# A change to a kernel

A Trainium2 kernel in Tile for eight cores. Each change is traced through the code before it is run; then its result is given, and at the end why.

## The inputs

From the reference program:

~~~python
kernel_name = 'mk_conv_seq_d1_conv_nchw256_4bc06a'
_drawn_inputs = setup_float32
def setup_float32(seed: int = 0):
    np.random.seed(seed)
    _w = jnp.asarray
    def _rec_inputs():
        import jax
        import jax.numpy as jnp
        _gk = jax.random.key(0)
        x = 7.22e-05 + 1 * jax.random.normal(jax.random.fold_in(_gk, 1), (32, 256, 32, 32), jnp.float32)
        return x
    x = _rec_inputs()
    def _L0_conv_setup():
        import jax, jax.numpy as jnp
        import numpy as np
        T_FRAME = 8
        BN_EPS = 1e-05
        def _conv1x1(x_flat, w, b):
            return jnp.einsum('oc,ncp->nop', w, x_flat) + b[None, :, None]
        key = jax.random.key(0)
        ks = jax.random.split(key, 9)
        N, C, H, W = (32, 256, 32, 32)
        scale = 1.0 / np.sqrt(C)
        return {'x': jax.random.normal(ks[0], (N, C, H, W), dtype=jnp.float32), 'w1': jax.random.normal(ks[1], (C, C), dtype=jnp.float32) * scale, 'b1': jax.random.normal(ks[2], (C,), dtype=jnp.float32) * 0.01, 'w2': jax.random.normal(ks[3], (C, C), dtype=jnp.float32) * scale, 'b2': jax.random.normal(ks[4], (C,), dtype=jnp.float32) * 0.01, 'w0': jax.random.normal(ks[5], (C, C), dtype=jnp.float32) * scale, 'b0': jax.random.normal(ks[6], (C,), dtype=jnp.float32) * 0.01, 'gamma': jax.random.normal(ks[7], (C,), dtype=jnp.float32) * 0.1 + 1.0, 'beta': jax.random.normal(ks[8], (C,), dtype=jnp.float32) * 0.01}
    _L0_conv_all = _L0_conv_setup()
    _L0_conv_in = {k: v for k, v in _L0_conv_all.items() if k in ('w1', 'b1', 'w2', 'b2', 'w0', 'b0', 'gamma', 'beta', )}
    del _L0_conv_all
    return {
        "x": x,
        "L0_conv_w1": _L0_conv_in["w1"],
        "L0_conv_b1": _L0_conv_in["b1"],
        "L0_conv_w2": _L0_conv_in["w2"],
        "L0_conv_b2": _L0_conv_in["b2"],
        "L0_conv_w0": _L0_conv_in["w0"],
        "L0_conv_b0": _L0_conv_in["b0"],
        "L0_conv_gamma": _L0_conv_in["gamma"],
        "L0_conv_beta": _L0_conv_in["beta"],
    }
def setup_float32(seed=0):
    import zlib
    import numpy as np
    out = dict(_drawn_inputs(seed))
    spreads = {}
    factors = {'L0_conv_b1': 8.0, 'L0_conv_b2': 8.0, 'L0_conv_b0': 8.0, 'L0_conv_beta': 8.0}
    for name, (base, spread) in spreads.items():
        noise = np.random.default_rng([zlib.crc32(name.encode()), seed]).standard_normal(out[name].shape)
        drawn = base * np.exp(spread * noise) if base else spread * noise
        out[name] = jnp.asarray(drawn.astype(out[name].dtype))
    for name, factor in factors.items():
        out[name] = (out[name] * factor).astype(out[name].dtype)
    return out
def setup_inputs():
    return {k: jnp.asarray(v).astype(jnp.bfloat16) for k, v in setup_float32(0).items()}
~~~

## The kernel

This version passes the check below.

~~~python
import contextlib
from concourse import bass, mybir
from concourse.libnrt import PhysicalAddress, logical_to_physical_core_id
from concourse.kernels.custom_comms.operand import get_peer_info
from concourse.masks import make_identity
BF = mybir.dt.bfloat16
F32 = mybir.dt.float32
F32R = mybir.dt.float32r
ET = mybir.EngineType
ACT = mybir.ActivationFunctionType
ALU = mybir.AluOpType
AX = mybir.AxisListType
P = 128
T = 8
NTOT = 32 * 1024
EPS = 1e-5
GROUP = [list(range(8))]
def input_shard_spec():
    return {"x": (("core_a", "core_b"), None, None, None)}
def route(arm, r):
    there = arm.logical - arm.logical % 8 + r
    p = PhysicalAddress.from_phys(
        logical_to_physical_core_id(there, arm.node_id_4, trn_type="TRN2"), node_id=arm.node_id_4)
    return get_peer_info(arm.pa, p)
def kernel(tc, ins, outs):
    nc = tc.nc
    with contextlib.ExitStack() as es:
        es.enter_context(tc.manual_schedule(engines={ET.PE, ET.Activation, ET.DVE, ET.SP}))
        body(tc, nc, ins, outs, es)
def body(tc, nc, ins, outs, es):
    out = outs[0]
    x = ins["x"]
    xv = x.rearrange("f (c p) y z -> f p c (y z)", p=P)
    keep = es.enter_context(tc.sbuf_pool(name="keep", bufs=1))
    ps = es.enter_context(tc.psum_pool(name="ps", bufs=1))
    pr = tc.sbuf_pool(name="pr", bufs=1, side="right")
    prE = pr.__enter__()
    pss = tc.psum_pool(name="pss", bufs=1, side="right")
    psS = pss.__enter__()
    psx = [tc.psum_pool(name="ps0", bufs=1)]
    psx.append(psx[0].__enter__())
    def S_tile(name):
        return psS.tile([P, 2, 512], F32, name=name, tag="S", bufs=2)
    def S3_tile(name):
        return psx[1].tile([P, 2, 512], F32, name=name, tag="S3", bufs=1)
    def u_tile(name, dt=F32, n=512):
        return ps.tile([P, n], dt, name=name, tag="u", bufs=2)
    turn, wide = [-1], [1]
    def c_tile(name, n=512):
        turn[0] += wide[0]
        if turn[0] % 4 < 2:
            return u_tile(name, n=n)
        return psx[1].tile([P, n], F32, name=name, tag="x", bufs=2)
    pv = tc.sbuf_pool(name="pv", bufs=1)
    pve = pv.__enter__()
    p1 = tc.sbuf_pool(name="p1", bufs=1)
    p1e = p1.__enter__()
    w1 = p1e.tile([P, 2, 256], BF, name="w1")
    w2 = p1e.tile([P, 2, 256], BF, name="w2")
    nc.scalar.dma_start(out=w2[:], in_=ins["L0_conv_w2"].rearrange("(o p) c -> p o c", p=P))
    pid = nc.sync.partition_id()
    h = pid % 2
    w0 = p1e.tile([P, 2, 256], BF, name="w0")
    xin = keep.tile([P, 2, T, 1024], BF, name="xin")
    vb = keep.tile([2, P], BF, name="vb")
    vecs = keep.tile([8, P], BF, name="vecs")
    def load_half(f, other, eng, h):
        start = 512 - h * 512 if other else h * 512
        eng.dma_start(out=xin[:, :, f, other * 512:(other + 1) * 512], in_=xv[f][:, :, bass.ds(start, 512)])
    def load_x(f):
        load_half(f, 0, nc.sync, h)
        load_half(f, 1, nc.sync, h)
    def row(nm):
        return ins[nm].rearrange("(o p) -> o p", p=P)
    nc.scalar.dma_start(out=w1[:], in_=ins["L0_conv_w1"].rearrange("(o p) c -> p o c", p=P))
    load_x(0)
    nc.sync.dma_start(out=w0[:], in_=ins["L0_conv_w0"].rearrange("(o p) c -> p o c", p=P))
    nc.scalar.dma_start(out=vb[:], in_=row("L0_conv_b1"))
    for k, nm in enumerate(("L0_conv_gamma", "L0_conv_beta")):
        for two in range(2):
            nc.gpsimd.dma_start(out=vecs[4 * k:4 * k + 4, 64 * two:64 * two + 64], in_=ins[nm].rearrange("(g c) -> g c", c=64))
    w0T = keep.tile([P, 2, 256], BF, name="w0T")
    ident = keep.tile([P, P], BF, name="ident")
    make_identity(nc, ident[:])
    junk = p1e.tile([P, 512], BF, name="junk")
    nc.vector.memset(junk[:], 0.0)
    warm = S3_tile("warm")
    def warm_pe(n, cols=512):
        for _ in range(n):
            nc.tensor.matmul(warm[:, 0, 0:cols], lhsT=junk[:, 0:P], rhs=junk[:, 0:cols], start=True, stop=True)
    warm_pe(5)
    warm_pe(1, 256)
    z = keep.tile([P, 4, 4, 512], BF, name="z")
    xr = keep.tile([P, 4, 4, 512], BF, name="xr")
    stat = keep.tile([P, 4, 2, 4], F32, name="stat")
    nc.gpsimd.memset(stat[:], 0.0)
    pkt = [keep.tile([P, 4, 2], F32, name=f"pkt{g}") for g in range(4)]
    nmax = keep.tile([P, 28], F32, name="nmax")
    Lsum = keep.tile([P, 28], F32, name="Lsum")
    Rall = keep.tile([P, 28], F32, name="Rall")
    ones = keep.tile([P, 1], BF, name="ones")
    nc.gpsimd.memset(ones[:], 1.0)
    scr = keep.tile([P, 2], F32, name="scr")
    load_x(1)
    load_x(2)
    for o in range(2):
        nc.sync.dma_start_transpose(out=w0T[:, :, o * P:(o + 1) * P], in_=w0[:, o, :])
    for f, o in ((3, 0), (3, 1), (4, 0), (5, 0), (6, 0), (7, 0), (4, 1), (5, 1), (6, 1), (7, 1)):
        load_half(f, o, nc.sync, h)
    xg = x.rearrange("(i two) (g c) y z -> g two c i (y z)", two=2, c=64)
    for g in range(4):
        for two in range(2):
            nc.sync.dma_start(out=xr[64 * two:64 * two + 64, g], in_=xg[g, two][:, :, bass.ds(h * 512, 512)])
    m_sb = keep.tile([P, 2, 256], BF, name="m_sb")
    r_sb = keep.tile([P, 2], F32, name="r_sb")
    vcol = keep.tile([P, 8], F32, name="vcol")
    b1c = keep.tile([P, 2], BF, name="b1c")
    attn = [(0, 0)] + [(t - 1, t - 2) for t in range(2, T)]
    a_of = [0, 0] + list(range(1, 7))
    qs, ETs, VT = {}, {}, {}
    late = []
    def q_mm1(i, half, kh, bank, t=slice(0, 512)):
        nc.tensor.matmul(bank, lhsT=m_sb[:, kh, half * P:(half + 1) * P], rhs=xin[:, kh, attn[i][0], t],
                         start=kh == 0, stop=kh == 1)
    def q_mm(i, half, bank):
        for kh in range(2):
            q_mm1(i, half, kh, bank)
    def do_q0():
        q_tiles(0)
        ta, tb = slice(0, P), slice(P, 512)
        qa = [u_tile(f"q0a{half}", n=P)[:] for half in range(2)]
        qb = [S3_tile("q0b0")[:, 0, 0:384], S_tile("q0b1")[:, 0, 0:384]]
        q_mm1(0, 0, 0, qa[0], ta)
        q_mm1(0, 0, 0, qb[0], tb)
        q_mm1(0, 1, 0, qa[1], ta)
        q_mm1(0, 0, 1, qa[0], ta)
        q_mm1(0, 1, 1, qa[1], ta)
        q_mm1(0, 1, 0, qb[1], tb)
        q_mm1(0, 0, 1, qb[0], tb)
        q_mm1(0, 1, 1, qb[1], tb)
        for t, q in ((ta, qa), (tb, qb)):
            nc.vector.tensor_scalar(qs[0][:, 0, t], q[0], r_sb[:, 0:1], None, ALU.add)
            nc.scalar.activation(qs[0][:, 1, t], q[1], ACT.Identity, bias=r_sb[:, 1:2])
    def q_tiles(i):
        qs[i] = p1e.tile([P, 2, 512], BF, name=f"q{i}", tag="q", bufs=5)
        ETs[i] = keep.tile([P, 8, 512], BF, name=f"ET{i}")
    def q_half(i, half):
        if half == 0:
            q_tiles(i)
        bank = c_tile(f"qp{i}_{half}")
        q_mm(i, half, bank[:])
        if half:
            nc.scalar.activation(qs[i][:, half, :], bank[:], ACT.Identity, bias=r_sb[:, half:half + 1])
        else:
            nc.vector.tensor_scalar(qs[i][:, half, :], bank[:], r_sb[:, half:half + 1], None, ALU.add)
    def do_q(i, banks, on_act=False):
        q_tiles(i)
        for half in range(2):
            q_mm(i, half, banks[half])
        if on_act:
            nc.scalar.activation(qs[i][:, 0, :], banks[0], ACT.Identity, bias=r_sb[:, 0:1])
        else:
            nc.vector.tensor_scalar(qs[i][:, 0, :], banks[0], r_sb[:, 0:1], None, ALU.add)
        nc.scalar.activation(qs[i][:, 1, :], banks[1], ACT.Identity, bias=r_sb[:, 1:2])
    def flush():
        while late:
            late.pop(0)()
    def do_S(i, tb, tile=S_tile, between=None):
        f2 = attn[i][1]
        sp = tile(f"sp{i}_{tb}")
        k = i * 4 + tb
        for kh in range(2):
            for n in range(2):
                nc.tensor.matmul(sp[:, n, :], lhsT=qs[i][:, kh, tb * P:(tb + 1) * P],
                                 rhs=xin[:, kh, f2, n * 512:(n + 1) * 512], start=kh == 0, stop=kh == 1)
        nc.vector.tensor_reduce(nmax[:, k:k + 1], sp[:], AX.XY, ALU.max, negate=True)
        if between:
            between()
        flush()
        E = prE.tile([P, 1024], BF, name=f"E{i}_{tb}", tag="E", bufs=12)
        nc.scalar.activation(E[:], sp[:].rearrange("p n t -> p (n t)"), ACT.Exp, bias=nmax[:, k:k + 1],
                             accum_out=Lsum[:, k:k + 1])
        def norm():
            if k < 10 and k % 2 == 0:
                waiting.append(scale)
                return
            n = k - len(waiting)
            nc.vector.reciprocal(Rall[:, n:k + 1], Lsum[:, n:k + 1])
            while waiting:
                waiting.pop(0)()
            scale()
        def scale():
            if k < 26:
                nc.gpsimd.tensor_scalar(E[:], E[:], Rall[:, k:k + 1], 1.0, ALU.mult, ALU.mult)
            else:
                nc.vector.tensor_scalar(E[:], E[:], Rall[:, k:k + 1], None, ALU.mult)
            def transpose():
                nc.sync.dma_start_transpose(out=ETs[i][:, :, tb * P:(tb + 1) * P], in_=E[:])
            if held is None or k < 4:
                transpose()
            else:
                held.append(transpose)
        late.append(norm)
    held, waiting = [], []
    for f in range(T):
        VT[0, f] = (pve if f < T - 2 else keep).tile([P, 8, P], BF, name=f"VT0_{f}")
    def V_part(hf, f, kh, bank):
        if kh == 0 and hf:
            VT[1, f] = ptail.tile([P, 8, P], BF, name=f"VT1_{f}")
        for j in range(4):
            t = slice((kh * 4 + j) * P, (kh * 4 + j + 1) * P)
            for c in range(2):
                nc.tensor.matmul(bank[:, j * P:(j + 1) * P], lhsT=xin[:, c, f, t],
                                 rhs=w0T[:, c, hf * P:(hf + 1) * P], start=c == 0, stop=c == 1)
        def evac(act=kh == 1):
            dst = VT[hf, f][:, kh * 4:(kh + 1) * 4, :].rearrange("p j o -> p (j o)")
            if act:
                nc.scalar.copy(dst, bank)
            else:
                nc.vector.tensor_copy(dst, bank)
        return evac
    zps = {}
    def z_mm(g, i, bank, js, t=slice(0, 512)):
        c = slice(g % 2 * 64, g % 2 * 64 + 64)
        for j in js:
            for two in range(2):
                f = 2 * i + two
                nc.tensor.matmul(bank[64 * two:64 * two + 64], lhsT=VT[g // 2, f][:, j, c], rhs=ETs[a_of[f]][:, j, t],
                                 start=j == 0, stop=j == 7, tile_position=(0, 64 * two))
    def z_stats(g, i, bank):
        sq = keep.tile([P, 512], BF, name=f"sq{g}_{i}", tag="sq", bufs=1)
        nc.vector.tensor_scalar(z[:, g, i], bank, 1.0, None, ALU.mult, ALU.add, accum_out=stat[:, g, 0, i:i + 1])
        nc.scalar.activation(sq[:], bank, ACT.Square, scale=NTOT ** 0.5, accum_out=stat[:, g, 1, i:i + 1])
    def z_pair(g, i):
        bank = c_tile(f"z{g}_{i}")[:]
        z_mm(g, i, bank, range(8))
        return lambda: z_stats(g, i, bank)
    rows = [slice(0, 256), slice(256, 384), slice(384, 512)]
    def z_last(g):
        for th, t in enumerate(rows):
            bank = c_tile(f"zl{g}_{th}", n=t.stop - t.start)[:]
            z_mm(g, 3, bank, range(8), t)
            k = [pkt[g][:, 1 + th, i:i + 1] for i in range(2)]
            sq = keep.tile([P, t.stop - t.start], BF, name=f"sql{g}_{th}", tag="sql", bufs=2)
            nc.scalar.activation(sq[:], bank, ACT.Square, scale=NTOT ** 0.5, accum_out=k[1])
            nc.vector.tensor_scalar(z[:, g, 3, t], bank, 1.0, None, ALU.mult, ALU.add, accum_out=k[0])
            if th == 0:
                for i in range(2):
                    nc.vector.tensor_reduce(pkt[g][:, 0, i:i + 1], stat[:, g, i, 0:3], AX.X, ALU.add)
        return nc.vector.tensor_copy(scr[:, 1:2], pkt[g][:, len(rows), 0:1])
    first = {}
    def prep_first(g):
        first[g] = keep.tile([P, 512], BF, name=f"zg{g}", tag="zg", bufs=1)
        nc.vector.tensor_scalar(first[g][:], z[:, g, 0], vcol[:, g:g + 1], None, ALU.mult)
    def add_beta(g, eng):
        eng.tensor_scalar(xr[:, g], xr[:, g], vcol[:, 4 + g:5 + g], 1.0, ALU.add, ALU.mult)
    vp = u_tile("vp", BF, 1024)
    nc.tensor.transpose(vp[:, 0:2], vb[:], ident[0:2, 0:2])
    nc.vector.tensor_copy(b1c[:], vp[:, 0:2])
    mp = [S_tile(f"mp{mh}") for mh in range(2)]
    for mh in range(2):
        for oh in range(2):
            nc.tensor.matmul(mp[mh][:, 0, 0:256], lhsT=w1[:, oh, mh * P:(mh + 1) * P], rhs=w2[:, oh, :],
                             start=oh == 0, stop=oh == 1)
    nc.vector.tensor_scalar(m_sb[:, 0, 0:P], mp[0][:, 0, 0:P], 1.0 / 16, None, ALU.mult)
    nc.scalar.activation(m_sb[:, 1, :], mp[1][:, 0, 0:256], ACT.Identity, scale=1.0 / 16)
    nc.vector.tensor_scalar(m_sb[:, 0, P:256], mp[0][:, 0, P:256], 1.0 / 16, None, ALU.mult)
    rp = u_tile("rp")
    for mh in range(2):
        for oh in range(2):
            nc.tensor.matmul(rp[:, mh:mh + 1], lhsT=w2[:, oh, mh * P:(mh + 1) * P], rhs=b1c[:, oh:oh + 1],
                             start=oh == 0, stop=oh == 1)
    nc.vector.tensor_scalar(r_sb[:], rp[:, 0:2], 1.0 / 16, None, ALU.mult)
    do_q0()
    def prep_vecs():
        wp = c_tile("wp")[:].bitcast(BF)
        nc.tensor.transpose(wp[:, 0:8], vecs[:], ident[0:8, 0:8])
        nc.scalar.copy(vcol[:], wp[:, 0:8])
    def give_V(cc, sem, tiles):
        for arm in tc.SwitchCoreId([ET.Pool], n=256):
            i = route(arm, arm.logical % 8 ^ 1)
            for v in tiles:
                cc.remote_dma(v[:, 4:8, :], v[:, 0:4, :], remote_sem=sem, pid=i.peer_pid,
                              routing_id=i.peer_routing_id, dma_engine_mask=i.peer_dma_mask)
            cc.wait_inc(sem, bin(i.peer_dma_mask).count("1") * len(tiles), acquire=[v[:, 4:8, :] for v in tiles])
    def exchange():
        nonlocal held
        tiles = [VT[0, f] for f in range(T)]
        with tc.collective(replica_groups=GROUP, shared_outs=[v[:, 4:8, :] for v in tiles], sems=1, stream=2) as cc:
            give_V(cc, cc.sems[0], tiles)
        for transpose in held:
            transpose()
        held = None
    do_S(0, 0, S_tile)
    def q1():
        flush()
        do_q(1, [u_tile("q1a")[:], u_tile("q1b")[:]])
    do_S(0, 1, S_tile, between=q1)
    do_S(0, 2, S3_tile)
    do_S(0, 3, S_tile)
    do_q(2, [u_tile("q2a")[:], u_tile("q2b")[:]])
    do_S(1, 0, S_tile)
    do_S(1, 1, S3_tile)
    def swap_psx(n, four):
        psx[0].__exit__(None, None, None)
        psx[:] = [tc.psum_pool(name=f"ps{n}", bufs=1)]
        psx.append(psx[0].__enter__())
        turn[0], wide[0] = -1 if four else 0, four
    swap_psx(1, 1)
    def V0(f):
        V_part(0, f, 0, c_tile(f"v0_{f}")[:])(f % 2 == 1)
    def q(i):
        return [lambda: q_half(i, 0), lambda: q_half(i, 1)]
    def z0(i):
        def part(k):
            if k == 0:
                zps[i] = c_tile(f"z0_{i}")[:]
            z_mm(0, i, zps[i], range(2 * k, 2 * k + 2))
            if k == 3:
                z_stats(0, i, zps[i])
        return [lambda k=k: part(k) for k in range(4)]
    zps = {}
    work = {6: [lambda: V0(0), lambda: V0(1)], 7: [lambda: V0(2), lambda: V0(3)],
            8: [lambda: V0(4), lambda: V0(5), lambda: V0(6)], 9: [lambda: V0(7)] + q(3), 10: q(4)}
    zq = q(5) + q(6) + z0(0) + z0(1) + z0(2)
    for u in range(11, 28):
        work[u] = [zq.pop(0) for _ in range(2 if u < 13 else u % 4 == 1)]
    work[12].append(prep_vecs)
    for u in range(6, 28):
        if u == 13:
            swap_psx(2, 0)
        tile = S3_tile if u >= 13 and u % 3 == 2 else S_tile
        first_S = u == 7
        if first_S:
            do_S(u // 4, u % 4, tile)
        for w in work[u]:
            w()
        if not first_S:
            do_S(u // 4, u % 4, tile)
        if u == 9:
            exchange()
    flush()
    for g in range(2):
        add_beta(g, nc.gpsimd)
    nc.scalar.activation(scr[:, 0:1], ones[:], ACT.Sqrt)
    swap_psx(3, 1)
    turn[0] = 1
    while zq:
        zq.pop(0)()
    prep_first(0)
    pss.__exit__(None, None, None)
    psy = es.enter_context(tc.psum_pool(name="psy", bufs=1, side="right"))
    def y_tile(name, n=512):
        return psy.tile([P, n], F32, name=name, tag="y", bufs=4)
    p1.__exit__(None, None, None)
    pr.__exit__(None, None, None)
    ptail = es.enter_context(tc.sbuf_pool(name="ptail", bufs=1, side="right"))
    recv = [ptail.tile([P, 8 - 1, 4, 512], BF, name="recv0")]
    gath = [keep.tile([P, 2, 32, 2], F32, name=f"gath{g}") for g in range(4)]
    sm = [keep.tile([P, 10], F32, name=f"sm{g}") for g in range(4)]
    def V1(f):
        return [V_part(1, f, kh, y_tile(f"v1_{f}_{kh}")[:]) for kh in range(2)]
    def chain(g, between=None):
        st, var, sq, rstd, a, mg, nb = sm[g][:, 0:2], *(sm[g][:, 2 + i:3 + i] for i in range(6))
        gamma, zg = vcol[:, g:g + 1], first[g]
        nc.vector.tensor_reduce(st, gath[g][:].rearrange("p s r k -> p k (s r)"), AX.X, ALU.add)
        nc.vector.tensor_scalar(var, st[:, 1:2], 1.0 / (NTOT * NTOT), EPS, ALU.mult, ALU.add)
        nc.vector.scalar_tensor_tensor(sq, st[:, 0:1], st[:, 0:1], st[:, 1:2], ALU.mult, ALU.min)
        nc.vector.scalar_tensor_tensor(mg, st[:, 0:1], 1.0 / NTOT, gamma, ALU.mult, ALU.mult)
        nc.scalar.activation(rstd, sq, ACT.Sqrt, scale=-1.0 / (NTOT * NTOT), bias=var)
        if between:
            between()
        nc.vector.tensor_scalar(zg[:], zg[:], mg, None, ALU.subtract)
        nc.vector.reciprocal(rstd, rstd)
        nc.vector.scalar_tensor_tensor(nb, mg, -1.0, rstd, ALU.mult, ALU.mult)
        nc.vector.tensor_tensor(a, gamma, rstd, ALU.mult)
        for i in (1, 2):
            nc.scalar.activation(z[:, g, i], z[:, g, i], ACT.Identity, bias=nb, scale=a)
        nc.vector.scalar_tensor_tensor(z[:, g, 0], zg[:], rstd, xr[:, g, 0], ALU.mult, ALU.add)
        nc.vector.tensor_tensor(z[:, g, 1], z[:, g, 1], xr[:, g, 1], ALU.add)
        nc.vector.tensor_scalar(z[:, g, 3], z[:, g, 3], a, nb, ALU.mult, ALU.add)
        third = nc.vector.tensor_tensor(z[:, g, 2], z[:, g, 2], xr[:, g, 2], ALU.add)
        nc.vector.tensor_tensor(z[:, g, 3], z[:, g, 3], xr[:, g, 3], ALU.add)
        return third
    ov = out.rearrange("(v i two) (g c) y x -> v g two c i (y x)", v=4, two=2, c=64)
    n_sem = 14
    def broadcast(cc, sems, g):
        inc, n = 0, 0
        for k, (dst, src) in enumerate(((slice(0, P), slice(0, P)), (slice(0, 64), slice(64, P)), (slice(64, P), slice(0, 64)))):
            inc += cc.remote_dma_broadcast_einops(gath[g][dst, int(k > 0)].rearrange("p (r a) k -> p r (a k)", a=4),
                                                  pkt[g][src].rearrange("p a k -> p (a k)"), remote_sem=sems[8],
                                                  repeat="R p f -> S p R f")
        cc.wait_inc(sems[8], inc, acquire=[gath[g][:]])
    lo, hi = slice(0, 2), slice(2, 4)
    received = [(s, sl) for sl in (lo, hi) for s in range(1, 8)]
    n_held = [6, 6, 9, 0]
    def stores(cc, sems, g, third, hold=None, given=(), sent=None):
        for arm in tc.SwitchCoreId([ET.Pool, ET.SP], n=256):
            r = arm.logical % 8
            pair = route(arm, r ^ 1)
            n_in = bin(pair.peer_dma_mask).count("1") * len(given)
            for v in given:
                cc.remote_dma(v[:, 4:8, :], v[:, 0:4, :], remote_sem=sems[9], local_sem=sems[10], pid=pair.peer_pid,
                              routing_id=pair.peer_routing_id, dma_engine_mask=pair.peer_dma_mask)
            if given:
                cc.wait_inc(sems[9], n_in, acquire=[v[:, 4:8, :] for v in given])
            if r == 0:
                cc.wait_entry_barrier(synchronizes=[])
                def store(s, sl, g=g):
                    for two in range(2):
                        p = slice(64 * two, 64 * two + 64)
                        src = recv[g % 2][p, s - 1, sl] if s else z[p, g, sl]
                        one = nc.sync.dma_start(out=ov[s // 2, g, two][:, sl, (s % 2) * 512:(s % 2) * 512 + 512], in_=src)
                        if two == 0:
                            ret = one
                    return ret
                if g:
                    for n, (s, sl) in enumerate(received[len(received) - n_held[g - 1]:]):
                        one = store(s, sl, g - 1)
                        if n == 0:
                            tc.add_manual_dep(one.ins, hold.ins.name, mybir.DependencyInfo(
                                mybir.DependencyClass.Sync, mybir.DependencyReason.DATA), reason="behind the sums")
                if g == 0:
                    store(0, slice(0, 1))
                    store(0, slice(1, 2))
                else:
                    store(0, lo)
                store(0, hi)
                for k, sl in enumerate((lo, hi)):
                    for q, (a, b) in enumerate(((1, 4), (4, 6), (6, 8))):
                        cc.wait_inc(sems[3 * k + q], (16 if q == 0 else 8) * (b - a), acquire=[recv[g % 2][:, a - 1:b - 1, sl]])
                        for s in range(a, b):
                            if (s, sl) in received[:len(received) - n_held[g]]:
                                store(s, sl)
            else:
                i = route(arm, 0)
                done = dict(local_sem=sems[11]) if g < 3 else {}
                for k, sl in enumerate((lo, hi)):
                    one = cc.remote_dma(recv[g % 2][:, r - 1, sl], z[:, g, sl], remote_sem=sems[3 * k + max(r // 2 - 1, 0)],
                                        pid=i.peer_pid, routing_id=i.peer_routing_id, dma_engine_mask=i.peer_dma_mask, **done)
                if g:
                    cc0, sem0 = sent
                    cc0.wait_inc(sem0, bin(i.peer_dma_mask).count("1") * 2, acquire_for_writing=[z[:, g - 1]], block_collective=True)
            if given:
                cc.wait_inc(sems[10], n_in, acquire_for_writing=[v[:, 0:4, :] for v in given], block_collective=True)
        return cc, sems[11]
    z_last(0)
    own_V = [V_part(1, f, 0, y_tile(f"v1_{f}_0")[:]) for f in range(4)]
    own_V[0](False)
    own_V[1](True)
    with tc.collective(replica_groups=GROUP, shared_outs=[gath[0][:], recv[0][:]] + [VT[1, f][:, 4:8, :] for f in range(4)], sems=4 * n_sem) as cc:
        sems = cc.sems[3 * n_sem:]
        broadcast(cc, sems, 0)
        give_V(cc, sems[12], [VT[1, f] for f in range(2)])
        own_V[2](True)
        e0 = z_pair(1, 0)
        third = chain(0, lambda: own_V[3](True))
        e1 = z_pair(1, 1)
        e0()
        e1()
        sent = stores(cc, sems, 0, third, given=[VT[1, f] for f in range(2, 4)])
    z_pair(1, 2)()
    prep_first(1)
    pv.__exit__(None, None, None)
    tail = es.enter_context(tc.sbuf_pool(name="tail", bufs=1))
    recv.append(tail.tile([P, 8 - 1, 4, 512], BF, name="recv1"))
    with tc.collective(replica_groups=GROUP, shared_outs=[gath[1][:], recv[1][:]], sems=n_sem, stream=1) as cc:
        hold = z_last(1)
        broadcast(cc, cc.sems, 1)
        v = V1(4) + V1(5)
        v[1](True)
        third = chain(1, lambda: v[3](True))
        v[0](False)
        v[2](False)
        sent = stores(cc, cc.sems, 1, third, hold, sent=sent)
    for ev in V1(6) + V1(7):
        ev()
    for i in range(3):
        z_pair(2, i)()
        if i == 0:
            add_beta(2, nc.vector)
            add_beta(3, nc.vector)
            prep_first(2)
    with tc.collective(replica_groups=GROUP, shared_outs=[gath[2][:], recv[0][:]], sems=n_sem, stream=3) as cc:
        hold = z_last(2)
        broadcast(cc, cc.sems, 2)
        e0, e1 = z_pair(3, 0), z_pair(3, 1)
        third = chain(2)
        e0()
        e1()
        sent = stores(cc, cc.sems, 2, third, hold, sent=sent)
    z_pair(3, 2)()
    prep_first(3)
    with tc.collective(replica_groups=GROUP, shared_outs=[gath[3][:], recv[1][:]], sems=n_sem, stream=4) as cc:
        hold = z_last(3)
        broadcast(cc, cc.sems, 3)
        third = chain(3)
        stores(cc, cc.sems, 3, third, hold, sent=sent)
    psx[0].__exit__(None, None, None)
~~~

## The check

Each version is built for the chip and then run in the instruction-level simulator with its race detector on. The run must end, and the outputs must be finite and agree with the reference within bounds. A version can fail by a data race, a semaphore race, a deadlock, NaN or inf, wrong values, a read of memory that it has not written, or a refusal by the build. The simulator fills memory that was never written with NaN and refuses most reads of bytes that still belong to an earlier tile. Tile gives a tile its slot at its first write; tiles of one tag take their slots in the order in which the code first writes them, while other ready work may be reordered; a deadlock over slots is found when the kernel is built.

## Change 1, to the kernel above

~~~diff
--- before.py
+++ after.py
@@ -101,16 +101,15 @@
     ones = keep.tile([P, 1], BF, name="ones")
     nc.gpsimd.memset(ones[:], 1.0)
     scr = keep.tile([P, 2], F32, name="scr")
-    load_x(1)
-    load_x(2)
+    for f in range(1, 4):
+        load_half(f, 0, nc.sync, h)
     for o in range(2):
         nc.sync.dma_start_transpose(out=w0T[:, :, o * P:(o + 1) * P], in_=w0[:, o, :])
-    for f, o in ((3, 0), (3, 1), (4, 0), (5, 0), (6, 0), (7, 0), (4, 1), (5, 1), (6, 1), (7, 1)):
-        load_half(f, o, nc.sync, h)
+    for f in range(4, T):
+        load_half(f, 0, nc.sync, h)
+    for f in range(1, T):
+        load_half(f, 1, nc.sync, h)
     xg = x.rearrange("(i two) (g c) y z -> g two c i (y z)", two=2, c=64)
-    for g in range(4):
-        for two in range(2):
-            nc.sync.dma_start(out=xr[64 * two:64 * two + 64, g], in_=xg[g, two][:, :, bass.ds(h * 512, 512)])
     m_sb = keep.tile([P, 2, 256], BF, name="m_sb")
     r_sb = keep.tile([P, 2], F32, name="r_sb")
     vcol = keep.tile([P, 8], F32, name="vcol")
@@ -196,7 +195,7 @@
                 nc.vector.tensor_scalar(E[:], E[:], Rall[:, k:k + 1], None, ALU.mult)
             def transpose():
                 nc.sync.dma_start_transpose(out=ETs[i][:, :, tb * P:(tb + 1) * P], in_=E[:])
-            if held is None or k < 4:
+            if held is None or k < 2:
                 transpose()
             else:
                 held.append(transpose)
@@ -253,7 +252,7 @@
         first[g] = keep.tile([P, 512], BF, name=f"zg{g}", tag="zg", bufs=1)
         nc.vector.tensor_scalar(first[g][:], z[:, g, 0], vcol[:, g:g + 1], None, ALU.mult)
     def add_beta(g, eng):
-        eng.tensor_scalar(xr[:, g], xr[:, g], vcol[:, 4 + g:5 + g], 1.0, ALU.add, ALU.mult)
+        eng.tensor_scalar(xr[:, g], xr[:, g], vcol[:, 4 + g:5 + g], None, ALU.add)
     vp = u_tile("vp", BF, 1024)
     nc.tensor.transpose(vp[:, 0:2], vb[:], ident[0:2, 0:2])
     nc.vector.tensor_copy(b1c[:], vp[:, 0:2])
@@ -299,8 +298,6 @@
     do_S(0, 2, S3_tile)
     do_S(0, 3, S_tile)
     do_q(2, [u_tile("q2a")[:], u_tile("q2b")[:]])
-    do_S(1, 0, S_tile)
-    do_S(1, 1, S3_tile)
     def swap_psx(n, four):
         psx[0].__exit__(None, None, None)
         psx[:] = [tc.psum_pool(name=f"ps{n}", bufs=1)]
@@ -320,34 +317,36 @@
                 z_stats(0, i, zps[i])
         return [lambda k=k: part(k) for k in range(4)]
     zps = {}
-    work = {6: [lambda: V0(0), lambda: V0(1)], 7: [lambda: V0(2), lambda: V0(3)],
-            8: [lambda: V0(4), lambda: V0(5), lambda: V0(6)], 9: [lambda: V0(7)] + q(3), 10: q(4)}
+    work = {u: [lambda u=u: V0(2 * u - 8), lambda u=u: V0(2 * u - 7)] for u in range(4, 8)}
+    work[8], work[9], work[10] = [], q(3), q(4)
     zq = q(5) + q(6) + z0(0) + z0(1) + z0(2)
     for u in range(11, 28):
         work[u] = [zq.pop(0) for _ in range(2 if u < 13 else u % 4 == 1)]
     work[12].append(prep_vecs)
-    for u in range(6, 28):
+    for u in range(4, 28):
         if u == 13:
             swap_psx(2, 0)
         tile = S3_tile if u >= 13 and u % 3 == 2 else S_tile
-        first_S = u == 7
+        first_S = u < 8
         if first_S:
             do_S(u // 4, u % 4, tile)
         for w in work[u]:
             w()
         if not first_S:
             do_S(u // 4, u % 4, tile)
-        if u == 9:
+        if u == 7:
             exchange()
     flush()
-    for g in range(2):
-        add_beta(g, nc.gpsimd)
+    for g in range(4):
+        for two in range(2):
+            nc.sync.dma_start(out=xr[64 * two:64 * two + 64, g], in_=xg[g, two][:, :, bass.ds(h * 512, 512)])
     nc.scalar.activation(scr[:, 0:1], ones[:], ACT.Sqrt)
     swap_psx(3, 1)
-    turn[0] = 1
+    turn[0] = -1
     while zq:
         zq.pop(0)()
     prep_first(0)
+    add_beta(0, nc.vector)
     pss.__exit__(None, None, None)
     psy = es.enter_context(tc.psum_pool(name="psy", bufs=1, side="right"))
     def y_tile(name, n=512):
@@ -355,7 +354,7 @@
     p1.__exit__(None, None, None)
     pr.__exit__(None, None, None)
     ptail = es.enter_context(tc.sbuf_pool(name="ptail", bufs=1, side="right"))
-    recv = [ptail.tile([P, 8 - 1, 4, 512], BF, name="recv0")]
+    recv = [ptail.tile([P, 4, 8 - 1, 512], BF, name="recv0")]
     gath = [keep.tile([P, 2, 32, 2], F32, name=f"gath{g}") for g in range(4)]
     sm = [keep.tile([P, 10], F32, name=f"sm{g}") for g in range(4)]
     def V1(f):
@@ -392,8 +391,8 @@
                                                   repeat="R p f -> S p R f")
         cc.wait_inc(sems[8], inc, acquire=[gath[g][:]])
     lo, hi = slice(0, 2), slice(2, 4)
-    received = [(s, sl) for sl in (lo, hi) for s in range(1, 8)]
-    n_held = [6, 6, 9, 0]
+    received = [(s, i) for i in range(4) for s in (1, 2, 4, 6)]
+    n_held = [8, 8, 12, 0]
     def stores(cc, sems, g, third, hold=None, given=(), sent=None):
         for arm in tc.SwitchCoreId([ET.Pool, ET.SP], n=256):
             r = arm.logical % 8
@@ -406,37 +405,32 @@
                 cc.wait_inc(sems[9], n_in, acquire=[v[:, 4:8, :] for v in given])
             if r == 0:
                 cc.wait_entry_barrier(synchronizes=[])
-                def store(s, sl, g=g):
-                    for two in range(2):
-                        p = slice(64 * two, 64 * two + 64)
-                        src = recv[g % 2][p, s - 1, sl] if s else z[p, g, sl]
-                        one = nc.sync.dma_start(out=ov[s // 2, g, two][:, sl, (s % 2) * 512:(s % 2) * 512 + 512], in_=src)
-                        if two == 0:
-                            ret = one
-                    return ret
+                def store(s, i, g=g):
+                    dst = ov[s // 2, g][:, :, i]
+                    if s < 2:
+                        src, dst = recv[g % 2][:, i, 0] if s else z[:, g, i], dst[:, :, s * 512:s * 512 + 512]
+                    else:
+                        src = recv[g % 2][:, i, s - 1:s + 1].rearrange("p r a -> p (r a)")
+                    return nc.sync.dma_start(out=dst, in_=src.rearrange("(two c) a -> two c a", two=2))
                 if g:
-                    for n, (s, sl) in enumerate(received[len(received) - n_held[g - 1]:]):
-                        one = store(s, sl, g - 1)
+                    for n, (s, i) in enumerate(received[len(received) - n_held[g - 1]:]):
+                        one = store(s, i, g - 1)
                         if n == 0:
                             tc.add_manual_dep(one.ins, hold.ins.name, mybir.DependencyInfo(
                                 mybir.DependencyClass.Sync, mybir.DependencyReason.DATA), reason="behind the sums")
-                if g == 0:
-                    store(0, slice(0, 1))
-                    store(0, slice(1, 2))
-                else:
-                    store(0, lo)
-                store(0, hi)
+                for i in range(4):
+                    store(0, i)
                 for k, sl in enumerate((lo, hi)):
                     for q, (a, b) in enumerate(((1, 4), (4, 6), (6, 8))):
-                        cc.wait_inc(sems[3 * k + q], (16 if q == 0 else 8) * (b - a), acquire=[recv[g % 2][:, a - 1:b - 1, sl]])
-                        for s in range(a, b):
-                            if (s, sl) in received[:len(received) - n_held[g]]:
-                                store(s, sl)
+                        cc.wait_inc(sems[3 * k + q], (16 if q == 0 else 8) * (b - a), acquire=[recv[g % 2][:, sl, a - 1:b - 1]])
+                    for s, i in received[:len(received) - n_held[g]]:
+                        if i // 2 == k:
+                            store(s, i)
             else:
                 i = route(arm, 0)
                 done = dict(local_sem=sems[11]) if g < 3 else {}
                 for k, sl in enumerate((lo, hi)):
-                    one = cc.remote_dma(recv[g % 2][:, r - 1, sl], z[:, g, sl], remote_sem=sems[3 * k + max(r // 2 - 1, 0)],
+                    one = cc.remote_dma(recv[g % 2][:, sl, r - 1], z[:, g, sl], remote_sem=sems[3 * k + max(r // 2 - 1, 0)],
                                         pid=i.peer_pid, routing_id=i.peer_routing_id, dma_engine_mask=i.peer_dma_mask, **done)
                 if g:
                     cc0, sem0 = sent
@@ -461,9 +455,10 @@
         sent = stores(cc, sems, 0, third, given=[VT[1, f] for f in range(2, 4)])
     z_pair(1, 2)()
     prep_first(1)
+    add_beta(1, nc.vector)
     pv.__exit__(None, None, None)
     tail = es.enter_context(tc.sbuf_pool(name="tail", bufs=1))
-    recv.append(tail.tile([P, 8 - 1, 4, 512], BF, name="recv1"))
+    recv.append(tail.tile([P, 4, 8 - 1, 512], BF, name="recv1"))
     with tc.collective(replica_groups=GROUP, shared_outs=[gath[1][:], recv[1][:]], sems=n_sem, stream=1) as cc:
         hold = z_last(1)
         broadcast(cc, cc.sems, 1)
~~~

### Trace

1. The hunks, in order.
 - Load order: own halves of `xin` frames 1 to 3, the two `w0T` transposes, own halves 4 to 7, then other halves 1 to 7. The eight `xr` loads leave this place.
 - `held` threshold: `k < 4` becomes `k < 2`.
 - `add_beta`: second scalar becomes `None`, one op `ALU.add`.
 - `do_S(1, 0)` and `do_S(1, 1)` leave their place, and the loop starts at `u = 4`.
 - `work[4..7]` hold the eight `V0`, `work[8]` is empty, `exchange()` runs at `u == 7`.
 - `xr` loads go behind `flush()`; `turn[0] = -1` replaces 1; `add_beta(0)` and `add_beta(1)` move to VectorE after `prep_first`.
 - `recv` becomes `[P, 4, 7, 512]`; `received`, `n_held`, `store`, the acquires and the remote destination follow.

2. Loads. Does each frame still arrive under its reader? The loop over `range(1, 4)` writes columns 0..511 of frames 1, 2, 3; `range(4, T)` those of 4..7; the last loop columns 512..1023 of 1..7. Frame 0 comes from `load_x(0)`. All 16 halves are written once. `do_S(0, *)` and `do_S(1, *)` have `f2` 0. The first read of a far half of frame 1 is `do_S(2, 0)` at u=8, a tracked dependency. `V_part(0, f, 0, ...)` reads `t` 0..511 only. Nothing these loads wait for comes after them. Closed.

3. Loop start. For u=4..7 `first_S = u < 8`, so `do_S(1, 0)` to `do_S(1, 3)` run with `qs[1]`, written by `q1`. The lambdas give `V0(0),V0(1)` at u=4, `V0(2),V0(3)` at 5, `V0(4),V0(5)` at 6, `V0(6),V0(7)` at 7; `u=u` binds early. `exchange()` follows the work of u=7, so all eight own halves are written before the sends. `qs[3]` is made at u=9 and read at u=12; `qs[4]` at u=10, read at 16. The q tag has five slots: q5 at u=11 takes q0's, read last at `do_S(0, 3)`; q6 at u=12 takes q1's, read last at u=7. No slot waits for a later reader.

4. PSUM. `swap_psx(1, 1)` now precedes `do_S(1, 0)`. Is an `S3` tile wanted while ps1 is open? `tile = S3_tile if u >= 13 and u % 3 == 2`, so u=4..12 use the S tag alone. Banks: S 4, u 2, and either S3 2 or x 2, a total of 8. Through u=12 the `c_tile` calls are 8 + 2 + 2 + 2 + 2 + 1 = 17, all inside ps1. At u=13 `wide` is 0 and z0_0 lands in u.

5. `turn[0] = -1`. z0_1 and z0_2 get turns 0 and 1, both u; `z_last(0)` gets 2, 3, 4: x, x, u; z1_0 gets 5 (u), z1_1 gets 6 (x). Before the change the same sequence was shifted by two, so u and x swap roles. With two slots each, is any bank wanted while two earlier ones await an evacuation written later? z1_0 and z1_1 are open together, one in u and one in x; z0_1 is evacuated by its own part 3 before z0_2 starts. No cycle forms.

6. Held transposes. k=0 and 1 transpose at the flush of k=1's norm. By u=7, flush has run norms up to k=6: scales 2 to 5 ran and hold four transposes; scale 6 sits in `waiting`; norm 7 is in `late`. `exchange()` issues the four and sets `held = None`; the rest transpose directly. The E tag has 12 slots, so at u=7 eight E tiles fit without any release. ETs[0] is complete in program order before z0(0) at u=13.

7. `xr`. Who writes it before the first read? The eight loads follow `flush()` on SP, and `h` is a value of that queue. `add_beta(0, nc.vector)` reads `xr[:, 0]` later and `chain(0)` after it. `add_beta(1)` follows `prep_first(1)` and precedes `chain(1)`; 2 and 3 keep their place. Each g gets beta once. `vcol` is written at u=12. bf16 data with an fp32 `[P,1]` scalar is legal on VectorE: the Trainium skill lets the engine read such a scalar at its own dtype.

8. `recv` geometry. Bytes per partition: 4·7·512·2 = 28672, as before. A sender r writes `[:, sl, r - 1]`, shape [128, 2, 512], equal to `z[:, g, sl]`. Acquires cover slots 0..2, 3..4, 5..6 for both i of `sl`. Stores: s=1 reads slot 0; s=2 slots 1,2; s=4 slots 3,4; s=6 slots 5,6. Cores 2 and 3 are the two halves of v=1, so `s // 2` and a full row of 1024 are right. For s<2 the destination is columns `s * 512`. All three waits of a k precede its stores, and semaphore totals per q are unchanged.

9. Held stores. 16 entries; g=0 stores the first 8 (i=0,1) and leaves 8; g=1 stores those 8 from `recv[0]` and leaves 8 of its own; g=2 stores 4 and leaves 12; g=3 stores the 12 and all its 16. First trip: k=0 passes i=0,1; k=1 finds none for g=0. The last trip g=3 passes i=2,3 at k=1. Each output block is written exactly once. `recv[0]` is emptied in collective 1, before collective 2 names it in `shared_outs`. The dependency on `hold` attaches to the first held store, as before.

10. New operand: `src.rearrange("(two c) a -> two c a", two=2)` on SBUF. The pattern is [64 rows, 2], [1 row, 64], [1, a]. Does its second dim step partitions? Yes, as written. The Trainium skill's DMA page warns that an SBUF-side pattern whose non-leading dim steps whole partitions builds and mis-addresses on the chip, because partitions come from dim 0. Taken literally, c=1 would run past the row. However, the two leading dims are adjacent and mergeable: 64 rows × 2 over 1 row × 64 is exactly one dim of 128 partitions, in the same element order as the DRAM side [2, 64, a]. Whether the lowering folds them is not in the printed lines. Under flat indexing the element order is correct: partition 64·two + c goes to `ov[..., two, c]`. This remains the one open risk. If unfolded and modelled as on the chip, it would yield out-of-range reads or wrong values.

11. Weighing. Loads, slots, banks, semaphore counts and store coverage all close. The riskiest new access is the partition-split store source; with flat or folded addressing, 64·two + c names the right partition and the acquire of `recv[g % 2][:, sl, a - 1:b - 1]` orders it. The forecast is a pass, with real doubt resting on that pattern.

Verdict before the run: it passes the check (chance of passing: 60 in 100).

### Result

The version was refused by the build.

~~~text
AssertionError: expected contiguous dims after the partition dim: ap=[[14336, 128], [3584, 2], [1, 512]]
~~~

## Trying a fix

The message refuses a pattern of 128 partitions with a row of 14336 elements, then two runs of 512 that lie 3584 apart. With `recv` now `[P, 4, 7, 512]`, a row is 4·7·512 = 14336 and one step of `i` is 7·512 = 3584, so the pattern is `recv[g % 2][:, sl, r - 1]`, the destination of `cc.remote_dma` in `stores`. In the old layout the two blocks of `sl` lay side by side, and the new shape with its new index parts them. The acquires are not meant: their runs are 512 times `b - a`. A repair has to make each send contiguous and keep the layout that gives a store its 1024-element row. One send per `i` does both. It doubles the increments on the receiver's semaphores and on `sems[11]`, so both announced counts must double.

~~~diff
--- before.py
+++ after.py
@@ -423,5 +423,5 @@
                 for k, sl in enumerate((lo, hi)):
                     for q, (a, b) in enumerate(((1, 4), (4, 6), (6, 8))):
-                        cc.wait_inc(sems[3 * k + q], (16 if q == 0 else 8) * (b - a), acquire=[recv[g % 2][:, sl, a - 1:b - 1]])
+                        cc.wait_inc(sems[3 * k + q], (32 if q == 0 else 16) * (b - a), acquire=[recv[g % 2][:, sl, a - 1:b - 1]])
                     for s, i in received[:len(received) - n_held[g]]:
                         if i // 2 == k:
@@ -430,10 +430,10 @@
                 i = route(arm, 0)
                 done = dict(local_sem=sems[11]) if g < 3 else {}
-                for k, sl in enumerate((lo, hi)):
-                    one = cc.remote_dma(recv[g % 2][:, sl, r - 1], z[:, g, sl], remote_sem=sems[3 * k + max(r // 2 - 1, 0)],
+                for n in range(4):
+                    one = cc.remote_dma(recv[g % 2][:, n, r - 1], z[:, g, n], remote_sem=sems[3 * (n // 2) + max(r // 2 - 1, 0)],
                                         pid=i.peer_pid, routing_id=i.peer_routing_id, dma_engine_mask=i.peer_dma_mask, **done)
                 if g:
                     cc0, sem0 = sent
-                    cc0.wait_inc(sem0, bin(i.peer_dma_mask).count("1") * 2, acquire_for_writing=[z[:, g - 1]], block_collective=True)
+                    cc0.wait_inc(sem0, bin(i.peer_dma_mask).count("1") * 4, acquire_for_writing=[z[:, g - 1]], block_collective=True)
             if given:
                 cc.wait_inc(sems[10], n_in, acquire_for_writing=[v[:, 0:4, :] for v in given], block_collective=True)
~~~

Each destination and each source is now one run of 512 per partition. Two sends per half give 96 on the first semaphore of a half and 32 on the other two, and four sends give the local count its factor of 4. The risk left is the second fault that the refusal may have hidden: the store source split by `(two c) a -> two c a`, whose second dimension steps partitions. That doubt outweighs the one over the counts. Chance of passing: 69 in 100.

The patched version was refused by the build.

~~~text
ValueError: I-4059: the build refuses the DMA traced at kernel.py:414. Dim 1 of its source access pattern on z_150, [[524288, 2], [8192, 64], [1, 512]] ([step, count] in elements), steps 1 partition, but only dim 0's step may select partitions of SB. Step partitions in dim 0 only: reorder the other side of the copy instead, or issue one DMA for each step of dim 1.
~~~

### A second try, on top of the first

The sends now get past the contiguity assertion of the first message. The fault that it hid now shows, the one left open in step 10 of the trace. The message names the source on `z_150`: a row of `z` is 4·4·512 = 8192 elements, so `src.rearrange("(two c) a -> two c a", two=2)` yields a first dimension of 64 rows, 524288, and a second of one row, 8192. Only the first dimension may select partitions. Every store from `recv` has the same split and would meet the same rule. The output side cannot fold instead, since `two` and `c` are not one even step there. A repair can issue one DMA for each `two`, over 64 partitions each. The first of the pair is returned, so that the dependency on `hold` stays ahead of both on the SP queue.

~~~diff
--- before.py
+++ after.py
@@ -412,5 +412,6 @@
                     else:
                         src = recv[g % 2][:, i, s - 1:s + 1].rearrange("p r a -> p (r a)")
-                    return nc.sync.dma_start(out=dst, in_=src.rearrange("(two c) a -> two c a", two=2))
+                    pair_out = [nc.sync.dma_start(out=dst[two], in_=src[64 * two:64 * two + 64]) for two in range(2)]
+                    return pair_out[0]
                 if g:
                     for n, (s, i) in enumerate(received[len(received) - n_held[g - 1]:]):
~~~

Each store source now steps partitions in its first dimension only, 64 of them, and `dst[two]` has the same shape, so partition 64·two + c still reaches channel c of its half. The 1024-element rows remain. SP issues twice as many stores, as pairs in queue order, and the held ones stay behind the sums. Left open are the doubled counts, which no run has tested yet, and races that only the simulator shows. Chance of passing: 83 in 100.

The patched version passed the check.

The run confirms that the pattern rules and the announced counts are met together; no run tested the doubled counts alone, and the patched version was not run on a chip. The patch cures the fault: four contiguous sends with matching counts, and partitions selected by the first dimension of each store. It gives up the change's single 128-partition store, so core 0 issues 40 output DMAs per `g` instead of 20, and each sender sends four times instead of twice. The printed lines show no other place to mend.

## Why change 1 failed

Two rules decide, both stated by the build. An SBUF operand of `remote_dma` must be contiguous after its partition dim. A DMA's SBUF operand may select partitions through dim 0 only; the Trainium skill's DMA page gives this rule too, since later steps are applied inside one partition's row.

Before the change, `recv[g % 2][:, r - 1, sl]` in a `[P, 8 - 1, 4, 512]` tile was one run of 1024, and each store sliced `p`, 64 partitions, for one `two`.

On a chip. The build refuses this version, so no program exists and nothing reaches a chip.

The trace in hindsight. Step 8 stopped short at a sentence that is true of the shapes alone: "A sender r writes `[:, sl, r - 1]`, shape [128, 2, 512], equal to `z[:, g, sl]`." It had counted the bytes of a row but not the step between the two blocks. The other sends of the printed kernel, such as the one to `v[:, 4:8, :]`, keep one run per partition.

Step 10 found the second fault and then weighed it too lightly. It relied on a fold of the two leading dims into 128 partitions, but the source kept the shape `[2, 64, a]`. On the output side `two` steps 256 channels while 64 steps of `c` cover 64, so that side cannot fold either. Step 11 then forecast a pass on "flat or folded addressing", and the build allowed neither.

The store coverage of step 9 holds. The unchanged semaphore totals of step 8 were right for two sends per sender and double with four.

To carry over. When a change swaps the dims of a tile that `remote_dma` writes or reads, write out the step and count of each dim of the slice, not only its shape, and check that everything after the partition dim is one contiguous run. When a `rearrange` leaves an SBUF operand of a DMA with a dim after the first that steps partitions, count it as a fault: for a split such as `(two c) a -> two c a`, issue one DMA for each outer part.
